# A change to a kernel

A Trainium2 kernel in raw Bass. Each change is traced through the code before it is run; then its result is given, and at the end why.

## The inputs

From the reference program:

~~~python
kernel_name = 'mk_flamingo_gated_d2_seqx_r8_4b49d9'
~~~

The reference program's inputs, by name, type and shape:

~~~text
x: float32 [8, 128, 128]
ctx_1024: float32 [8, 128, 128]
g_xattn: float32 [2]
g_ffn: float32 [2]
L0_xattn_wq: float32 [128, 128]
L0_xattn_bq: float32 [128]
L0_xattn_wk: float32 [128, 128]
L0_xattn_bk: float32 [128]
L0_xattn_wv: float32 [128, 128]
L0_xattn_bv: float32 [128]
L0_xattn_wo: float32 [128, 128]
L0_xattn_bo: float32 [128]
L0_ffn_Wg: float32 [16, 128]
L0_ffn_W1: float32 [16, 128, 128]
L0_ffn_b1: float32 [16, 128]
L0_ffn_W2: float32 [16, 128, 128]
L0_ffn_b2: float32 [16, 128]
L0_ffn_W3: float32 [16, 128, 128]
L0_ffn_b3: float32 [16, 128]
L1_xattn_Wq: float32 [128, 128]
L1_xattn_bq: float32 [128]
L1_xattn_Wk: float32 [128, 128]
L1_xattn_bk: float32 [128]
L1_xattn_Wv: float32 [128, 128]
L1_xattn_bv: float32 [128]
L1_ffn_weight: float32 [128, 128]
L1_ffn_aux_weight1: float32 [128, 128]
L1_ffn_aux_weight2: float32 [128, 128]
L1_ffn_bias: float32 [128]
~~~

## The kernel

This version passes the check below. Parts that the changes do not touch are left out, as marked.

~~~python
import numpy as np
import concourse.bass as bass
from concourse import mybir
from contextlib import ExitStack
F32 = mybir.dt.float32
F32R = mybir.dt.float32r
BF16 = mybir.dt.bfloat16
F16 = mybir.dt.float16
U32 = mybir.dt.uint32
ALU = mybir.AluOpType
ACT = mybir.ActivationFunctionType
AX = mybir.AxisListType.X
P = 128
D = 128
B = 8
HALVES = 2
HB = B // HALVES
HT = HB * P
T = B * P
H = 16
HD = D // H
E = 16
G = 4
EG = E // G
EPS = 1e-5
ROUTE_SCALE = 2.5
BIG = 3.0e38
TAKEN = 3.3e38
A_WK, A_WQ, A_ID, A_COL = 0, D, 2 * D, 3 * D
A_W = 3 * D + 4
(W_V, W_O, W_Q1, W_K1, W_F, W_A1, W_A2, W_G, W_LOW) = (0, 256, 384, 512, 640, 768, 896, 1024, 1024 + E)
B_W = W_LOW + G * G
Q_PARTS = (0, 0, 0, 1, 1, 2)
K_PARTS = (0, 1, 2, 0, 1, 0)
MAX_ROW = HD * len(Q_PARTS)
TWO_ONES = 0x3F803F80
GROUPS = 4
GH = H // GROUPS
NG = B * GROUPS
ST_LAG = 9
AV_LAG = ST_LAG + 3
VC = 3 * HD + 1
RING = 4
SETS = (range(0, HB), range(HB, HB + 2), range(HB + 2, B))
STEPS = NG + AV_LAG + GROUPS
EARLY = 2
CHUNKS = ((0, 2), (2, 5), (5, 10), (10, 16))
STEP_EXP = 42
STEP_N2 = 32
HRING = 4
WEB = 4
AHEAD = 2
def flamingo(nc, x, ctx_t, w_a, w_b, rows, gates, b2, w_big, b_cols, out):
    scale0 = float(HD) ** -0.5
    scale1 = float(D) ** -0.5
    web_dram = nc.dram_tensor("web_dram", [E, T], F32, kind="Internal").ap()
    stack = ExitStack()
    with stack:
        def sb(name, shape, dt=F32):
            return stack.enter_context(nc.sbuf_tensor(name, shape, dt))
        def sem(name):
            return stack.enter_context(nc.semaphore(name))
        def set_seqs(k):
            return slice(SETS[k].start, SETS[k].stop)
        def set_tok(k):
            return slice(SETS[k].start * P, SETS[k].stop * P)
        def set_cols(k):
            return slice(0, len(SETS[k]) * P)
        def norm_range(norm, k):
            return seqs_range(k) if norm <= 2 else SETS[k]
        def flat(ap):
            return ap.rearrange("p b t -> p (b t)")
        x0 = sb("x0", [P, B, D])
        x1 = sb("x1", [P, B, D])
        x2 = x0
        x3 = x1
        xn = sb("xn", [P, B, D])
        xn_t = sb("xn_t", [P, T])
        xh = sb("xh", [P, T], F32R)
        xl = sb("xl", [P, T], F32R)
        ctx_sb = sb("ctx_sb", [P, T])
        wa = sb("wa", [P, A_W])
        wb = sb("wb", [P, B_W])
        row_sb = sb("row_sb", [P, 4 * D])
        ones_row = sb("ones_row", [1, P])
        gate_sb = sb("gate_sb", [P, 4])
        tg = sb("tg", [P, 4])
        b2_sb = sb("b2_sb", [E, D])
        b2_twice = sb("b2_twice", [E, D])
        wh = sb("wh", [P, E, 3 * D], F32R)
# ... lines 91 to 125 left out
        with ExitStack() as first:
            def once(name, shape, dt=F32):
                return first.enter_context(nc.sbuf_tensor(name, shape, dt))
            pe = once("pe", [P, RING, GH * P])
            pe_free = flat(pe[:, :, :]).bitcast(BF16)
            parts = [once(f"parts{n}", [P, 3, HT], BF16) for n in range(2)]
            parts += [pe_free[:, n * 3 * HT:(n + 1) * 3 * HT].rearrange("p (s t) -> p s t", s=3) for n in range(2)]
            p1 = once("p1", [P, RING, GH * P], F16)
            p2 = once("p2", [P, RING, GH * P], F16)
        hh = sb("hh", [P, HRING, HT], F32R)
        hl = sb("hl", [P, HRING, HT], F32R)
        qs_free = qs[:, :, :].rearrange("p h t -> p (h t)").bitcast(F32)
        a1, th, uu, h0 = (qs_free[:, n * T:(n + 1) * T].rearrange("p (s t) -> p s t", s=2) for n in range(4))
        web, hw = (qs_free[:, n * T:(n + 2) * T].rearrange("p (s t) -> p s t", s=4) for n in (4, 6))
        ks_free = ks[:, :, :].rearrange("p h t -> p (h t)").bitcast(F32)
        y_t, q1_t, pr, pr_t, fft, x4 = (ks_free[:, n * T:(n + 1) * T] for n in range(6))
        pr, pr_t, fft, x4 = (t.rearrange("p (b t) -> p b t", b=B) for t in (pr, pr_t, fft, x4))
        w_first = ctx_sb[:, 0:EARLY * 3 * D].rearrange("p (e w) -> p e w", e=EARLY)
        w_rest = ks_free[:, 0:(E - EARLY) * 3 * D].rearrange("p (e w) -> p e w", e=E - EARLY)
        negm1 = sb("negm1", [P, 2, B])
        den1 = sb("den1", [P, 2, B])
        ps = stack.enter_context(nc.psum_tensor("ps", [P, 8, 512], F32))
        ident = wa[:, A_ID:A_ID + P]
        x_in, ctx_in = ([sem(f"{n}_in{h}") for h in range(HALVES)] for n in ("x", "ctx"))
        wa_in, wb_in, row_in, gate_in, b2_in, bcol_in = (
            sem(n) for n in ("wa_in", "wb_in", "row_in", "gate_in", "b2_in", "bcol_in"))
        rows_in = [sem(f"rows_in{n}") for n in range(4)]
        negm_in = [sem(f"negm_in{n}") for n in range(2)]
        web_in = [sem(f"web_in{n}") for n in range(WEB)]
        raw_in = [sem(f"raw_in{n}") for n in range(len(CHUNKS))]
        wt_out = sem("wt_out")
        out_done = sem("out_done")
# ... lines 158 to 164 left out
        v_proj, v_evac, v_bias, v_part1, v_rest, v_part2, v_done = (
            sem(n) for n in ("v_proj", "v_evac", "v_bias", "v_part1", "v_rest", "v_part2", "v_done"))
        k1_proj, k1_evac, wf_mm, wf_evac, tg_ready, identb_ready, xb_ready, bcol_ready = (
            sem(n) for n in ("k1_proj", "k1_evac", "wf_mm", "wf_evac", "tg_ready", "identb_ready", "xb_ready",
                             "bcol_ready"))
        s_ready, max_done, negm_ready, t_ready, t_evac = (
            sem(n) for n in ("s_ready", "max_done", "negm_ready", "t_ready", "t_evac"))
        st_ready, exp_done, p2_pool, p2_vec, av_done = (
            sem(n) for n in ("st_ready", "exp_done", "p2_pool", "p2_vec", "av_done"))
        o_done, o_proj, x1_done = (sem(n) for n in ("o_done", "o_proj", "x1_done"))
        x_split, gate_mm, gate_evac, gate_exp, wts_ready, wts_tr, wt_evac, b2_ready, b2_mm, low_done = (
            sem(n) for n in ("x_split", "gate_mm", "gate_evac", "gate_exp", "wts_ready", "wts_tr", "wt_evac",
                             "b2_ready", "b2_mm", "low_done"))
# ... lines 178 to 184 left out
        def wait(eng, s, count):
            if not isinstance(count, int) or count > 0:
                eng.wait_ge(s, count)
        def tok(b):
            return slice(b * P, (b + 1) * P)
        def half(h):
            return slice(h * HT, (h + 1) * HT)
        def seqs(h):
            return slice(h * HB, (h + 1) * HB)
        def seqs_range(h):
            return range(h * HB, (h + 1) * HB)
        def w_of(e):
            if isinstance(e, int) and e < EARLY:
                return w_first[:, e:e + 1, :]
            return w_rest[:, bass.ds(e - EARLY, 1), :]
        def by_vec(j):
            return j % GROUPS == GROUPS - 1
        def wait_p2(eng, j):
            if j >= 0:
                if by_vec(j):
                    eng.wait_ge(p2_vec, j // GROUPS + 1)
                else:
                    eng.wait_ge(p2_pool, j - j // GROUPS + 1)
        def t_before_negm(b):
            return b + max(0, b - 3)
        def t_before_o(b):
            return min(B, b + 4) + b
        NORMS = [(1, 0), (1, 1), (2, 0), (2, 1), (3, 0), (4, 0), (3, 1), (3, 2), (4, 1), (4, 2)]
        def norm_count(norm, h):
            return NORMS.index((norm, h)) + 1
        def stage_bank(stage, k):
            n = ("experts", "norm 3", "queries", "scores", "probabilities", "values", "norm 4", "last").index(stage)
            return (6, 0, 2)[k] + n % 2
        def norm_bank(norm, h):
            return 4 + h if norm == 1 else (0, 6)[h] if norm == 2 else stage_bank(f"norm {norm}", h)
        def gate_bank(h):
            return (1, 7)[h]
        def wts_bank(h):
            return (0, 6)[h]
        block = stack.enter_context(nc.Block())
        @block.sync
        def _(sp):
            x_t = x.rearrange("b t d -> t b d")
            sp.dma_start(x0[:, seqs(0), :], x_t[:, seqs(0), :]).then_inc(x_in[0], 16)
            sp.dma_start(wa[:, :], w_a).then_inc(wa_in, 16)
            sp.dma_start(x0[:, seqs(1), :], x_t[:, seqs(1), :]).then_inc(x_in[1], 16)
            for h in range(HALVES):
                sp.dma_start(ctx_sb[:, half(h)], ctx_t[:, half(h)]).then_inc(ctx_in[h], 16)
            sp.dma_start(wb[:, :], w_b).then_inc(wb_in, 16)
            sp.dma_start(row_sb[:, :], rows.partition_broadcast(P)).then_inc(row_in, 16)
            sp.dma_start(gate_sb[:, :], gates.partition_broadcast(P)).then_inc(gate_in, 16)
            for n in range(4):
                dst, terms = (qs, Q_PARTS) if n % 2 else (ks, K_PARTS)
                sp.wait_ge(pads, n + 1)
                for part, ready in enumerate((part1, part2, part3)):
                    sp.wait_ge(ready, n + 1)
                    for r, term in enumerate(terms):
                        if term == part:
                            sp.dma_start(dst[r * HD:(r + 1) * HD, :, half(n // 2)],
                                         parts[n][:, part, :]).then_inc(rows_in[n], 16)
            sp.dma_start(b2_sb[:, :], b2).then_inc(b2_in, 16)
            sp.dma_start(bcol[:, :, 1:3], b_cols).then_inc(bcol_in, 16)
            def bring_weights(c):
                lo, hi = CHUNKS[c]
                dst = w_first if c == 0 else w_rest[:, lo - EARLY:hi - EARLY, :]
                sp.dma_start(dst, w_big[:, lo:hi, :]).then_inc(raw_in[c], 16)
            sp.wait_ge(v_proj, 4)
            sp.wait_ge(k1_proj, 2)
            bring_weights(0)
            for b in range(B):
                sp.wait_ge(t_evac, t_before_negm(b) + 1)
                sp.dma_start(qs[MAX_ROW:MAX_ROW + 2, :, tok(b)], negm_rows[:, b % 2, :]).then_inc(negm_in[b % 2], 16)
            def store_weights(h):
                sp.wait_ge(wt_evac, h + 1)
                sp.dma_start(web_dram[:, half(h)], wt_t[:, half(h)]).then_inc(wt_out, 16)
                sp.wait_ge(wt_out, 16 * (h + 1))
            def spread(u, e, s, h):
                wait(sp, mult_done, u - (WEB - 1))
                sp.dma_start(web[:, s, :], web_dram[bass.ds(e, 1), half(h)].partition_broadcast(P))\
                    .then_inc(web_in[s], 16)
            sp.wait_ge(st_ready, NG)
            bring_weights(1)
            store_weights(0)
            for s in range(WEB):
                spread(s, s, s, 0)
            bring_weights(2)
            bring_weights(3)
            with sp.Fori(WEB, E - WEB + 1, WEB) as e:
                for s in range(WEB):
                    spread(e + s, e + s, s, 0)
            store_weights(1)
            with sp.Fori(0, E - WEB + 1, WEB) as e:
                for s in range(WEB):
                    spread(e + (E + s), e + s, s, 1)
            out_t = out.rearrange("b t d -> t b d")
            for k in range(len(SETS)):
                sp.wait_ge(x4_done, k + 1)
                sp.dma_start(out_t[:, set_seqs(k), :], x4[:, set_seqs(k), :]).then_inc(out_done, 16)
            sp.wait_ge(out_done, 16 * len(SETS))
        @block.gpsimd
        def _(pool):
            def root(norm, k):
                bs = norm_range(norm, k)
                pool.wait_ge(var_ready, norm_count(norm, k))
                pool.tensor_tensor(rstd[:, bs.start:bs.stop], var_eps[:, bs.start:bs.stop],
                                   minus_half[:, bs.start:bs.stop], ALU.pow).then_inc(rstd_ready, 1)
# ... lines 291 to 300 left out
            def add_bias(w, h):
                pool.wait_ge(v_evac, 2 * h + 2)
                v, bias = values[:, w, seqs(h), :], row_sb[:, (w + 1) * D:(w + 2) * D]
                pool.tensor_tensor(v, v, bias.unsqueeze(1).broadcast_to([P, HB, D]), ALU.add).then_inc(v_bias, 1)
            pool.wait_ge(row_in, 16)
            def values_rest(h):
                hv = slice(h * HB * H, (h + 1) * HB * H)
                vf = v0_flat[:, half(h)].rearrange("p (n d) -> p n d", d=HD)
                pool.wait_ge(v_part1, h + 1)
                pool.tensor_tensor(vf, vf, v_parts[:, hv, 2 * HD:3 * HD], ALU.subtract).then_inc(v_rest, 1)
            def values_third(h):
                hv = slice(h * HB * H, (h + 1) * HB * H)
                vf = v0_flat[:, half(h)].rearrange("p (n d) -> p n d", d=HD)
                pool.wait_ge(v_part2, h + 1)
                pool.tensor_tensor(v_parts[:, hv, 0:HD], vf, v_parts[:, hv, HD:2 * HD],
                                   ALU.subtract).then_inc(v_done, 1)
            def split13(e):
                pool.wait_ge(w_hi, e + 1)
                pool.tensor_tensor(wl[:, bass.ds(e, 1), 0:2 * D], w_of(e)[:, :, 0:2 * D],
                                   wh[:, bass.ds(e, 1), 0:2 * D].bitcast(F32), ALU.subtract).then_inc(w13_lo, 1)
# ... lines 321 to 324 left out
            for j in range(NG):
                if j == 5:
                    values_rest(1)
                if j == 7:
                    values_third(1)
                if j in (10, 13):
                    add_bias(1, (j - 10) // 3)
                if j == STEP_N2 - ST_LAG:
                    root(2, 0)
                if j in (NG - 6, NG - 2):
                    split13(0 if j == NG - 6 else 1)
                if not by_vec(j):
                    pool.wait_ge(exp_done, j + 1)
                    wait(pool, av_done, j - RING + 1)
                    pool.tensor_tensor(p2[:, j % RING, :], pe[:, j % RING, :], p1[:, j % RING, :],
                                       ALU.subtract).then_inc(p2_pool, 1)
            def weight(u, s, w):
                pool.wait_ge(web_in[w], (u - w) * (16 // WEB) + 16)
                pool.wait_ge(h0_done, u + 1)
                if not isinstance(u, int) or u >= HRING:
                    pool.wait_ge(lo_done[s], u - HRING + 2 - s)
                pool.tensor_tensor(hw[:, w, :], h0[:, s, :], web[:, w, :], ALU.mult).then_inc(mult_done, 1)
            def low_h(u, w):
                pool.wait_ge(hi_done, u + 1)
                pool.tensor_tensor(hl[:, w, :], hw[:, w, :], hh[:, w, :].bitcast(F32),
                                   ALU.subtract).then_inc(lo_done[1], 2)
            for u in range(2 * E):
                if EARLY <= u + AHEAD < E:
                    split13(u + AHEAD)
                if u >= 4 and u % 2 == 0:
                    low_h(u - 3, (u - 3) % HRING)
# ... lines 356 to 363 left out
        def _(act):
# ... lines 365 to 367 left out
            def first_part(n):
                col = A_COL + (1 - n % 2)
                act.wait_ge(proj_ready, n + 1)
                act.activation(parts[n][:, 0, :], ps[:, n, :], ACT.Identity, bias=wa[:, col:col + 1]).then_inc(part1, 1)
            def second_part(n):
                act.wait_ge(rest_ready, n + 1)
                act.activation(parts[n][:, 1, :], rest[:, n % 2, :], ACT.Copy).then_inc(part2, 1)
# ... lines 375 to 384 left out
            def values_out(n):
                act.wait_ge(v_proj, n + 1)
                act.activation(values[:, :, 2 * n:2 * n + 2, :],
                               ps[:, 6 + n % 2, :].rearrange("p (i w d) -> p w i d", i=2, w=2),
                               ACT.Copy).then_inc(v_evac, 1)
            def values_part(n, h):
                hv = slice(h * HB * H, (h + 1) * HB * H)
                act.wait_ge((v_bias, v_rest)[n], h + 1)
                act.activation(v_parts[:, hv, (2 - n) * HD:(3 - n) * HD],
                               v0_flat[:, half(h)].rearrange("p (n d) -> p n d", d=HD),
                               ACT.Copy).then_inc((v_part1, v_part2)[n], 1)
            values_out(0)
            values_out(1)
            for h in range(HALVES):
                act.wait_ge(k1_proj, h + 1)
                act.activation(k1_t[:, half(h)], ps[:, 4 + h, :], ACT.Identity,
                               bias=wa[:, A_COL + 3:A_COL + 4]).then_inc(k1_evac, 1)
            values_out(2)
            values_out(3)
            def norm_out(norm, k):
                bs = norm_range(norm, k)
                columns, src = slice(bs.start * P, bs.stop * P), ps[:, norm_bank(norm, k), 0:len(bs) * P]
                act.wait_ge(xn_tr, norm_count(norm, k))
                if norm == 2:
                    act.activation(xh[:, columns], src, ACT.Copy)
                act.activation(xn_t[:, columns], src, ACT.Copy).then_inc(xn_t_ready, 1)
            def gate_exponential(h):
                act.wait_ge(gate_evac, h + 1)
                act.activation(sg[:, seqs(h), :], raw[:, seqs(h), :], ACT.Exp, scale=-1.0).then_inc(gate_exp, 1)
            def high_w(e):
                if isinstance(e, int):
                    act.wait_ge(raw_in[[e < hi for lo, hi in CHUNKS].index(True)], 16)
                act.activation(wh[:, bass.ds(e, 1), :], w_of(e), ACT.Copy).then_inc(w_hi, 1)
            def high_h(u):
                w = u % HRING
                act.wait_ge(mult_done, u + 1)
                wait(act, w2_done, u - (HRING - 1))
                act.activation(hh[:, w, :], hw[:, w, :], ACT.Copy).then_inc(hi_done, 1)
            def first_product(u, e, s):
                act.wait_ge(a_ready, u + 1)
                wait(act, h0_done, u - 1)
                act.activation(a1[:, s, :], ps[:, s, :], ACT.Identity,
                               bias=bcol[:, bass.ds(e, 1), 1:2].rearrange("p e o -> p (e o)"))
                act.activation(th[:, s, :], ps[:, s, :], ACT.Tanh, scale=0.5,
                               bias=bcol[:, bass.ds(e, 1), 0:1].rearrange("p e o -> p (e o)")).then_inc(act_t, 1)
            for step in range(STEPS):
# ... lines 431 to 439 left out
                if step in (2, 3):
                    n = step - 2
                    act.wait_ge(wf_mm, n + 1)
                    act.activation(wf[:, n, :], ps[:, 7, 0:D], ACT.Copy).then_inc(wf_evac, 1)
                if step == 16:
                    act.wait_ge(bcol_in, 16)
                    act.activation(bcol[:, :, 0:1], bcol[:, :, 1:2], ACT.Copy, scale=0.5).then_inc(bcol_ready, 1)
                    act.wait_ge(b2_in, 16)
                    act.activation(b2_twice[:, :], b2_sb[:, :], ACT.Copy, scale=2.0).then_inc(b2_ready, 1)
                if step == STEP_N2 + 2:
                    norm_out(2, 0)
                if step == STEP_N2 + 4:
                    gate_exponential(0)
                if step in (STEP_EXP - 6, STEP_EXP - 4):
                    high_w(0 if step == STEP_EXP - 6 else 1)
                j = step - ST_LAG
                if j == 0:
                    act.wait_ge(rows_in[2], 16 * len(K_PARTS))
                    act.wait_ge(rows_in[3], 16 * len(Q_PARTS))
                if 0 <= j < NG:
                    act.wait_ge(st_ready, j + 1)
                    wait_p2(act, j - RING)
                    act.activation(pe[:, j % RING, :], ps[:, 2 + j % 2, :], ACT.Exp, scale=scale0)
                    wait(act, av_done, j - RING + 1)
# ... lines 464 to 470 left out
                        act.activation(negm_rows[:, b % 2, :], ps[0:2 * H, 6, 0:P // 2].bitcast(BF16),
                                       ACT.Copy).then_inc(t_evac, 1)
                    b = step // GROUPS - 4
                    if 0 <= b < B:
                        act.wait_ge(t_ready, t_before_o(b) + 1)
                        wait(act, o_proj, b - 1)
                        act.activation(o_t[:, b % 2, :], ps[:, 6, 0:P], ACT.Copy).then_inc(t_evac, 1)
                if step in (STEP_EXP + 1, STEP_EXP + 3):
                    u = (step - STEP_EXP - 1) // 2
                    high_w(u + AHEAD)
                    first_product(u, u, u)
            def y_out(k):
                h, first = divmod(SETS[k].start, HB)
                act.wait_ge(w2_done, E * (h + 1))
                act.activation(y_t[:, set_tok(k)], ps[:, 4 + h, first * P:(first + len(SETS[k])) * P],
                               ACT.Copy).then_inc(y_evac, 1)
            def queries(k):
                act.wait_ge(q1_mm, k + 1)
                act.activation(q1_t[:, set_tok(k)], ps[:, stage_bank("queries", k), set_cols(k)], ACT.Identity,
                               bias=wa[:, A_COL + 2:A_COL + 3]).then_inc(q1_evac, 1)
            def exponentials(k):
                act.wait_ge(negm1_done, k + 1)
                for i, b in enumerate(SETS[k]):
                    e = act.activation(pr[:, b, :], ps[:, stage_bank("scores", k), tok(i)], ACT.Exp, scale=scale1,
                                       bias=negm1[:, 1, b:b + 1], accum_out=den1[:, 0, b:b + 1])
                e.then_inc(p_done, 1)
            def last_tanh(k):
                act.wait_ge(f_mm, k + 1)
                act.activation(flat(fft[:, set_seqs(k), :]), ps[:, stage_bank("last", k), set_cols(k)],
                               ACT.Tanh).then_inc(f_tanh, 1)
            for u in range(EARLY, 2 * E):
                if u + AHEAD < E:
                    high_w(u + AHEAD)
                if u >= 3:
                    high_h(u - 3)
                first_product(u, u % E, u % 2)
                if u == 4:
                    norm_out(2, 1)
                if u == 7:
                    gate_exponential(1)
                if u == E + 3:
                    y_out(0)
                if u == E + 9:
                    norm_out(3, 0)
                if u == E + 11:
                    queries(0)
# ... lines 517 to 536 left out
        def _(pe_):
            def norm_turn(norm, k):
                pe_.wait_ge(xn_ready, norm_count(norm, k))
                turn_sequences(norm_range(norm, k), norm_bank(norm, k))
            def gate_scores(h):
                pe_.wait_ge(xn_t_ready, norm_count(2, h))
                for i in range(HB):
                    m = pe_.matmul(ps[:, gate_bank(h), i * E:(i + 1) * E], xn_t[:, tok(h * HB + i)],
                                   wb[:, W_G:W_G + E], start=True, stop=True)
                m.then_inc(gate_mm, 1)
            def turn_weights(h):
                pe_.wait_ge(wts_ready, h + 1)
                pe_.wait_ge(low_done, h + 1)
                for i in range(HB):
                    t = pe_.transpose(ps[0:E, wts_bank(h), tok(i)], wts[:, h * HB + i, :], ident)
                t.then_inc(wts_tr, 1)
            def turn_sequences(bs, bank):
                for i, b in enumerate(bs):
                    t = pe_.transpose(ps[:, bank, tok(i)], xn[:, b, :], ident)
                t.then_inc(xn_tr, 1)
# ... lines 557 to 566 left out
            def project_values(n):
                wait(pe_, v_evac, n - 1)
                for i in range(2):
                    m = pe_.matmul(ps[:, 6 + n % 2, i * 2 * D:(i + 1) * 2 * D], ctx_sb[:, tok(2 * n + i)],
                                   wb[:, W_V:W_V + 2 * D], start=True, stop=True)
                m.then_inc(v_proj, 1)
            pe_.wait_ge(wb_in, 16)
            project_values(0)
            project_values(1)
            for h in range(HALVES):
                pe_.matmul(ps[:, 4 + h, :], wb[:, W_K1:W_K1 + D], ctx_sb[:, half(h)], start=True,
                           stop=True).then_inc(k1_proj, 1)
            def up(u):
                h, e = divmod(u, E)
                wait(pe_, w13_lo, min(u, E - 1) + 1)
                for bank, col, freed, ready in ((u % 2, 0, act_t, a_ready), (2 + u % 2, D, h0_done, c_ready)):
                    wait(pe_, freed, u - 1)
                    cols = slice(col, col + D)
                    pe_.matmul(ps[:, bank, :], wh[:, e, cols], xh[:, half(h)], start=True, stop=False)
                    pe_.matmul(ps[:, bank, :], wh[:, e, cols], xl[:, half(h)], start=False, stop=False)
                    pe_.matmul(ps[:, bank, :], wl[:, e, cols], xh[:, half(h)], start=False,
                               stop=True).then_inc(ready, 1)
            for step in range(STEPS):
                if step in (1, 2):
                    project_values(step + 1)
                if step == 3:
                    pe_.wait_ge(v_evac, 4)
                    pe_.matmul(ps[:, 7, 0:D], wb[:, W_A1:W_A1 + D], wb[:, W_A2:W_A2 + D], start=True,
                               stop=True).then_inc(wf_mm, 1)
                if step == 4:
                    pe_.wait_ge(wf_evac, 1)
                    pe_.matmul(ps[:, 7, 0:D], wb[:, W_F:W_F + D], wf[:, 0, :], start=True, stop=True).then_inc(wf_mm, 1)
                if step == STEP_N2 + 2:
                    pe_.wait_ge(max_done, NG)
                    norm_turn(2, 0)
                if step == STEP_N2 + 3:
                    gate_scores(0)
                if step == STEP_N2 + 8:
                    turn_weights(0)
                j = step
                if j < NG:
                    b, g = divmod(j, GROUPS)
                    if j % (GROUPS * HB) == 0:
                        for n in (0, 1):
                            pe_.wait_ge(rows_in[2 * (b // HB) + n], 16 * len(Q_PARTS))
                    if j == 0:
                        pe_.wait_ge(rest_ready, 2)
# ... lines 614 to 619 left out
                if j == 0:
                    pe_.wait_ge(rest_ready, 4)
                if 0 <= j < NG:
                    b, g = divmod(j, GROUPS)
                    if g == 0:
# ... lines 625 to 631 left out
                if 0 <= j < NG:
# ... lines 633 to 637 left out
                    if g == 0:
                        wait(pe_, o_done, b - 1)
                    wait_p2(pe_, j)
                    for i in range(GH):
# ... lines 642 to 647 left out
                if step % GROUPS == 1:
# ... lines 649 to 658 left out
                    if 0 <= b < B:
                        pe_.wait_ge(o_done, b + 1)
                        wait(pe_, t_evac, t_before_o(b))
                        pe_.transpose(ps[:, 6, 0:P], o_nat[:, b % 2, :], ident).then_inc(t_ready, 1)
# ... lines 663 to 665 left out
                        pe_.wait_ge(t_evac, t_before_o(b) + 1)
                        if b == 0:
                            pe_.wait_ge(wf_evac, 2)
                        wait(pe_, x1_done, b)
                        pe_.matmul(ps[:, 7, 0:D], o_t[:, b % 2, :], wb[:, W_O:W_O + D], start=True,
                                   stop=True).then_inc(o_proj, 1)
                if step in (STEP_EXP, STEP_EXP + 2):
                    if step == STEP_EXP:
                        pe_.wait_ge(low_done, 1)
                        pe_.wait_ge(wt_evac, 1)
                        pe_.wait_ge(exp_done, NG)
                    up((step - STEP_EXP) // 2)
            def down(u):
                h, e = divmod(u, E)
                pe_.wait_ge(lo_done[u % 2], u + 2 - u % 2)
                wait(pe_, w2_lo, min(u, E - 1) + 1)
                y = ps[:, 4 + h, :]
                cols = slice(2 * D, 3 * D)
                pe_.matmul(y, wh[:, e, cols], hh[:, u % HRING, :], start=False, stop=False, skip_group_check=True)
                pe_.matmul(y, wh[:, e, cols], hl[:, u % HRING, :], start=False, stop=False, skip_group_check=True)
                pe_.matmul(y, wl[:, e, cols], hh[:, u % HRING, :], start=False, stop=True,
                           skip_group_check=True).then_inc(w2_done, 1)
            def open_sum(h):
                pe_.wait_ge(wt_evac, h + 1)
                pe_.matmul(ps[:, 4 + h, :], b2_twice[:, :], wt_t[:, half(h)], start=True, stop=True).then_inc(b2_mm, 1)
            def y_back(k):
                pe_.wait_ge(y_evac, k + 1)
                for i, b in enumerate(SETS[k]):
                    t = pe_.transpose(ps[:, stage_bank("experts", k), tok(i)], y_t[:, tok(b)], ident)
                t.then_inc(y_tr, 1)
            def queries(k):
                pe_.wait_ge(xn_t_ready, norm_count(3, k))
                pe_.matmul(ps[:, stage_bank("queries", k), set_cols(k)], wb[:, W_Q1:W_Q1 + D], xn_t[:, set_tok(k)],
                           start=True, stop=True).then_inc(q1_mm, 1)
            def scores(k):
                pe_.wait_ge(q1_evac, k + 1)
                for i, b in enumerate(SETS[k]):
                    m = pe_.matmul(ps[:, stage_bank("scores", k), tok(i)], q1_t[:, tok(b)], k1_t[:, tok(b)],
                                   start=True, stop=True)
                m.then_inc(s1_mm, 1)
            def turn_probabilities(k):
                pe_.wait_ge(p_done, k + 1)
                for i, b in enumerate(SETS[k]):
                    t = pe_.transpose(ps[:, stage_bank("probabilities", k), tok(i)], pr[:, b, :], ident)
                t.then_inc(p_tr, 1)
            def by_values(k):
                pe_.wait_ge(p_evac, k + 1)
                for i, b in enumerate(SETS[k]):
                    m = pe_.matmul(ps[:, stage_bank("values", k), tok(i)], pr_t[:, b, :], v1[:, b, :],
                                   start=True, stop=True)
                m.then_inc(av1_mm, 1)
            def last_product(k):
                bank = ps[:, stage_bank("last", k), :]
                pe_.wait_ge(var_ready, norm_count(4, k))
                pe_.matmul(bank[:, set_cols(k)].rearrange("p (b d) -> p b d", d=D), ones_row[:, :],
                           row_sb[0:1, 3 * D:4 * D].unsqueeze(1).broadcast_to([1, len(SETS[k]), D]), start=True,
                           stop=True)
                pe_.wait_ge(xn_t_ready, norm_count(4, k))
                for i, b in enumerate(SETS[k]):
                    m = pe_.matmul(bank[:, tok(i)], xn_t[:, tok(b)], wf[:, 1, :], start=False, stop=True,
                                   skip_group_check=True)
                m.then_inc(f_mm, 1)
            pe_.wait_ge(o_done, B)
            pe_.wait_ge(b2_ready, 1)
            open_sum(0)
            for u in range(EARLY, 2 * E):
                if u == E:
                    pe_.wait_ge(low_done, 2)
                up(u)
                if u >= HRING:
                    down(u - HRING)
                if u == 4:
                    pe_.wait_ge(x1_done, B)
                    norm_turn(2, 1)
                if u == 6:
# ... lines 741 to 778 left out
        def _(dve):
            chain = [0]
            def link(ins):
                chain[0] += 1
                ins.then_inc(vec, 1)
                dve.wait_ge(vec, chain[0])
            def statistics(src, bs):
                for b in bs:
                    s = dve.bn_stats(stats[:, b, :], src[:, b, :])
                link(s)
                for b in bs:
                    s = dve.bn_aggr(mv[:, b, :], stats[:, b, :])
                link(s)
                dve.tensor_scalar(var_eps[:, bs.start:bs.stop], mv[:, bs.start:bs.stop, 1:2]
                                  .rearrange("p b o -> p (b o)"), EPS, None, ALU.add).then_inc(var_ready, 1)
            def scaled(src, bs):
                for b in bs:
                    s = dve.tensor_scalar(xn[:, b, :], src[:, b, :], mv[:, b, 0:1], rstd[:, b:b + 1], ALU.subtract,
                                          ALU.mult)
                return s
            def normalise(norm, k, src):
                dve.wait_ge(rstd_ready, norm_count(norm, k))
                scaled(src, norm_range(norm, k)).then_inc(xn_ready, 1)
            def norm_low(h):
                dve.wait_ge(xn_t_ready, norm_count(2, h))
                dve.tensor_tensor(xl[:, half(h)], ps[:, norm_bank(2, h), :], xh[:, half(h)].bitcast(F32),
                                  ALU.subtract).then_inc(low_done, 1)
            def gate_out(h):
                dve.wait_ge(gate_mm, h + 1)
                dve.tensor_copy(raw[:, seqs(h), :], ps[:, gate_bank(h), 0:HB * E].rearrange("p (b e) -> p b e", b=HB))\
                    .then_inc(gate_evac, 1)
            def compare_groups(h):
                r, g = raw[:, seqs(h), :], gmax[:, seqs(h), :]
                dve.memset(cand[:, seqs(h), 0:4], BIG)
                dve.wait_ge(gate_evac, h + 1)
                link(dve.tensor_reduce(g.rearrange("p b g -> p (b g)"), r.rearrange("p b (g e) -> p (b g) e", g=G), AX,
                                       ALU.max))
                mine = g.unsqueeze(3).broadcast_to([P, HB, G, G])
                other = g.unsqueeze(2).broadcast_to([P, HB, G, G])
                dve.tensor_tensor(cmp_a[:, seqs(h)], other, mine, ALU.is_gt)
                link(dve.tensor_tensor(cmp_b[:, seqs(h)], other, mine, ALU.is_ge))
            def rank_groups(h):
                above, level, place = cmp_a[:, seqs(h)], cmp_b[:, seqs(h)], rank[:, seqs(h), :]
                before = wb[:, W_LOW:W_LOW + G * G].rearrange("p (g o) -> p g o", g=G).unsqueeze(1)\
                    .broadcast_to([P, HB, G, G])
                link(dve.tensor_tensor(level, level, before, ALU.mult))
                link(dve.tensor_tensor(above, above, level, ALU.max))
                link(dve.tensor_reduce(place, above, AX, ALU.add))
            def candidates(h):
                r, place = raw[:, seqs(h), :], rank[:, seqs(h), :]
                link(dve.tensor_scalar(place, place, 2.0, -BIG, ALU.is_ge, ALU.mult))
                link(dve.tensor_tensor(cand[:, seqs(h), 4:4 + E].rearrange("p b (g e) -> p b g e", g=G),
                                       r.rearrange("p b (g e) -> p b g e", g=G),
                                       place.unsqueeze(3).broadcast_to([P, HB, G, EG]), ALU.add))
                for b in seqs_range(h):
                    m = dve.max(top8[:, b, :], cand[:, b, :])
                link(m)
            def mark_chosen(h):
                for b in seqs_range(h):
                    m = dve.match_replace(left[:, b, :], top8[:, b, :], cand[:, b, :], TAKEN)
                link(m)
            def sigmoids(h):
                sig = sg[:, seqs(h)]
                dve.wait_ge(gate_exp, h + 1)
                link(dve.tensor_scalar(sig, sig, 1.0, None, ALU.add))
                link(dve.reciprocal(sig, sig))
            def share(h):
                sig, chosen, w, total = (t[:, seqs(h)] for t in (sg, left, wts, wsum))
                link(dve.scalar_tensor_tensor(w, chosen[:, :, 4:4 + E], (BIG + TAKEN) / 2, sig, ALU.is_ge, ALU.mult))
                link(dve.tensor_reduce(total, w, AX, ALU.add))
                link(dve.reciprocal(total, total))
                link(dve.tensor_scalar(total, total, ROUTE_SCALE / 2, None, ALU.mult))
                dve.tensor_tensor(w, w, total.unsqueeze(2).broadcast_to([P, HB, E]), ALU.mult).then_inc(wts_ready, 1)
            def weights_out(h):
                dve.wait_ge(wts_tr, h + 1)
                dve.tensor_copy(wt_t[:, half(h)], ps[0:E, wts_bank(h), :]).then_inc(wt_evac, 1)
            def low_h(u):
                w = u % HRING
                dve.wait_ge(hi_done, u + 1)
                dve.tensor_tensor(hl[:, w, :], hw[:, w, :], hh[:, w, :].bitcast(F32),
                                  ALU.subtract).then_inc(lo_done[u % 2], 2)
            def product(u):
                e, s = u % E, u % 2
                dve.wait_ge(act_t, u + 1)
                dve.scalar_tensor_tensor(uu[:, s, :], th[:, s, :], 1.0, a1[:, s, :], ALU.add,
                                         ALU.mult).then_inc(vec_u, 1)
                if u < E:
                    split2(e)
                dve.wait_ge(c_ready, u + 1)
                wait(dve, mult_done, u - 1)
                dve.wait_ge(vec_u, u + 1)
                dve.scalar_tensor_tensor(h0[:, s, :], ps[:, 2 + s, :], bcol[:, e, 2:3], uu[:, s, :], ALU.add,
                                         ALU.mult).then_inc(h0_done, 1)
            def split2(e):
                dve.wait_ge(w_hi, e + 1)
                dve.tensor_tensor(wl[:, bass.ds(e, 1), 2 * D:3 * D], w_of(e)[:, :, 2 * D:3 * D],
                                  wh[:, bass.ds(e, 1), 2 * D:3 * D].bitcast(F32), ALU.subtract).then_inc(w2_lo, 1)
# ... lines 876 to 890 left out
            dve.wait_ge(tg_ready, 1)
            dve.scalar_tensor_tensor(x0[:, :, :], row_sb[:, 0:D].unsqueeze(1).broadcast_to([P, B, D]), tg[:, 0:1],
                                     x0[:, :, :], ALU.mult, ALU.add).then_inc(xb_ready, 1)
            for step in range(STEPS):
                if step == STEP_N2:
                    dve.wait_ge(x1_done, HB)
                    statistics(x1, seqs_range(0))
                if step == STEP_N2 + 1:
                    normalise(2, 0, x1)
                if step == STEP_N2 + 3:
                    norm_low(0)
                if step == STEP_N2 + 4:
                    gate_out(0)
                if step == STEP_N2 + 5:
                    compare_groups(0)
                    rank_groups(0)
                if step == STEP_N2 + 6:
                    candidates(0)
                    mark_chosen(0)
                if step == STEP_N2 + 7:
                    sigmoids(0)
                    share(0)
                if step == STEP_N2 + 9:
                    weights_out(0)
                if step in (STEP_EXP + 1, STEP_EXP + 3):
                    u = (step - STEP_EXP - 1) // 2
                    product(u)
                j = step
                if j < NG:
                    b, g = divmod(j, GROUPS)
                    dve.wait_ge(s_ready, j + 1)
                    m = dve.tensor_reduce(negm[:, b % 2, g * GH:(g + 1) * GH],
                                          ps[:, j % 2, :].rearrange("p (i k) -> p i k", i=GH), AX, ALU.max,
                                          negate=True)
                    m.then_inc(max_done, 1)
                    if g == GROUPS - 1:
                        dve.wait_ge(max_done, j + 1)
                        wait(dve, t_ready, t_before_negm(b - 2) + 1 if b >= 2 else 0)
                        link(dve.tensor_copy(negm_parts[:, b % 2, 0:H], negm[:, b % 2, :]))
                        dve.tensor_tensor(negm_parts[:, b % 2, H:2 * H], negm[:, b % 2, :], negm_parts[:, b % 2, 0:H],
                                          ALU.subtract).then_inc(negm_ready, 1)
                j = step - ST_LAG - 1
                if 0 <= j < NG and by_vec(j):
                    dve.wait_ge(exp_done, j + 1)
                    wait(dve, av_done, j - RING + 1)
                    dve.tensor_tensor(p2[:, j % RING, :], pe[:, j % RING, :], p1[:, j % RING, :],
                                      ALU.subtract).then_inc(p2_vec, 1)
                if step % GROUPS == 0:
                    b = step // GROUPS - 4
                    if 0 <= b < B:
                        dve.wait_ge(av_done, GROUPS * (b + 1))
                        wait(dve, t_ready, t_before_o(b - 2) + 1 if b >= 2 else 0)
                        o = ps[:, 4 + b % 2, 0:H * VC].rearrange("p (h v) -> p h v", h=H)
                        dve.tensor_reduce(o_sum[:, b % 2, :].rearrange("p (h d) -> p h d", h=H),
                                          o[:, :, 0:3 * HD].rearrange("p h (t d) -> p h d t", t=3), AX, ALU.add)
                        link(dve.reciprocal(den[:, b % 2, :], o[:, :, 3 * HD:VC].rearrange("p h v -> p (h v)")))
                        dve.tensor_tensor(o_nat[:, b % 2, :].rearrange("p (h d) -> p h d", h=H),
                                          o_sum[:, b % 2, :].rearrange("p (h d) -> p h d", h=H),
                                          den[:, b % 2, :].unsqueeze(2).broadcast_to([P, H, HD]),
                                          ALU.mult).then_inc(o_done, 1)
                if step % GROUPS == 3:
                    b = step // GROUPS - 4
# ... lines 953 to 957 left out
            def after_experts(k):
                dve.wait_ge(y_tr, k + 1)
                link(dve.scalar_tensor_tensor(flat(x2[:, set_seqs(k), :]), ps[:, stage_bank("experts", k), set_cols(k)],
                                              tg[:, 2:3], flat(x1[:, set_seqs(k), :]), ALU.mult, ALU.add))
                statistics(x2, SETS[k])
            def maxima(k):
                dve.wait_ge(s1_mm, k + 1)
                link(dve.tensor_reduce(negm1[:, 0, set_seqs(k)],
                                       ps[:, stage_bank("scores", k), set_cols(k)].rearrange("p (b k) -> p b k", k=P),
                                       AX, ALU.max, negate=True))
                dve.tensor_scalar(negm1[:, 1, set_seqs(k)], negm1[:, 0, set_seqs(k)], scale1, None,
                                  ALU.mult).then_inc(negm1_done, 1)
            def probabilities_out(k):
                dve.wait_ge(p_tr, k + 1)
                dve.tensor_copy(flat(pr_t[:, set_seqs(k), :]),
                                ps[:, stage_bank("probabilities", k), set_cols(k)]).then_inc(p_evac, 1)
                link(dve.reciprocal(den1[:, 1, set_seqs(k)], den1[:, 0, set_seqs(k)]))
                link(dve.tensor_scalar(den1[:, 1, set_seqs(k)], den1[:, 1, set_seqs(k)], tg[:, 1:2], None, ALU.mult))
            def after_attention(k):
                dve.wait_ge(av1_mm, k + 1)
                for i, b in enumerate(SETS[k]):
                    m = dve.scalar_tensor_tensor(x3[:, b, :], ps[:, stage_bank("values", k), tok(i)],
                                                 den1[:, 1, b:b + 1], x2[:, b, :], ALU.mult, ALU.add)
                link(m)
                statistics(x3, SETS[k])
            def result(k):
                dve.wait_ge(f_tanh, k + 1)
                dve.scalar_tensor_tensor(x4[:, set_seqs(k), :], fft[:, set_seqs(k), :], tg[:, 3:4],
                                         x3[:, set_seqs(k), :], ALU.mult, ALU.add).then_inc(x4_done, 1)
            dve.wait_ge(x1_done, B)
            statistics(x1, seqs_range(1))
            for u in range(EARLY, 2 * E):
                if u >= 3 and u % 2:
                    low_h(u - 3)
                product(u)
                if u == 2:
                    normalise(2, 1, x1)
                if u == 5:
                    norm_low(1)
                if u == 6:
                    gate_out(1)
# ... lines 999 to 1039 left out
def kernel(**inputs):
# ... lines 1041 to 1043 left out
    def by_depth(a):
        return a.reshape(H, HD, -1).transpose(1, 0, 2).reshape(D, -1)
# ... lines 1046 to 1065 left out
    for name in arrays:
        arrays[name] = np.ascontiguousarray(arrays[name])
        args.append(nc.dram_tensor(name, arrays[name].shape, F32, kind="ExternalInput").ap())
    args.append(nc.dram_tensor("out", (B, P, D), F32, kind="ExternalOutput").ap())
# ... lines 1070 to 1073 left out
~~~

## The check

Each version is built for the chip and then run in the instruction-level simulator with its race detector on. The run must end, and the outputs must be finite and agree with the reference within bounds. A version can fail by a data race, a semaphore race, a deadlock, NaN or inf, wrong values, a read of memory that it has not written, or a refusal by the build. The simulator fills memory that was never written with NaN and refuses most reads of bytes that still belong to an earlier tile. The race detector takes semaphore waits and drains, with what follows from them, as order. Queue order serves between TensorE's matmuls and transposes, except in the row-tile case below; on another engine it does not order a compute instruction's write after an earlier compute instruction's read, whatever the distance. It also counts as data races, when nothing orders them, two engines on one PSUM bank and 32-partition quadrant, reads included; two matmuls from different row tiles of one tiling mode into one bank and quadrant; and two Pool instructions in which different Q7 cores both read or both write the same 16 partitions, the cores being counted from each operand's start partition. A wait on an engine's compute instruction covers its earlier compute instructions. Most reads of SBUF or PSUM bytes last written under another tensor's name are refused, padding included.

## Change 1, to the kernel above

~~~diff
--- before.py
+++ after.py
@@ -41,11 +41,14 @@
 AV_LAG = ST_LAG + 3
 VC = 3 * HD + 1
 RING = 4
+LOW_GROUPS = (15, 19, 24, 28)
 SETS = (range(0, HB), range(HB, HB + 2), range(HB + 2, B))
 STEPS = NG + AV_LAG + GROUPS
-EARLY = 2
-CHUNKS = ((0, 2), (2, 5), (5, 10), (10, 16))
+EARLY = 4
+CHUNKS = ((0, 4), (4, 7), (7, 11), (11, 16))
+STARTED = 2
 STEP_EXP = 42
+HIGH_STEPS = (20, 24, 28, 32)
 STEP_N2 = 32
 HRING = 4
 WEB = 4
@@ -78,7 +81,8 @@
         xn_t = sb("xn_t", [P, T])
         xh = sb("xh", [P, T], F32R)
         xl = sb("xl", [P, T], F32R)
-        ctx_sb = sb("ctx_sb", [P, T])
+        w_first = sb("w_first", [P, EARLY, 3 * D])
+        ctx_sb = flat(w_first[:, :, :])[:, 0:T]
         wa = sb("wa", [P, A_W])
         wb = sb("wb", [P, B_W])
         row_sb = sb("row_sb", [P, 4 * D])
@@ -140,7 +144,6 @@
         ks_free = ks[:, :, :].rearrange("p h t -> p (h t)").bitcast(F32)
         y_t, q1_t, pr, pr_t, fft, x4 = (ks_free[:, n * T:(n + 1) * T] for n in range(6))
         pr, pr_t, fft, x4 = (t.rearrange("p (b t) -> p b t", b=B) for t in (pr, pr_t, fft, x4))
-        w_first = ctx_sb[:, 0:EARLY * 3 * D].rearrange("p (e w) -> p e w", e=EARLY)
         w_rest = ks_free[:, 0:(E - EARLY) * 3 * D].rearrange("p (e w) -> p e w", e=E - EARLY)
         negm1 = sb("negm1", [P, 2, B])
         den1 = sb("den1", [P, 2, B])
@@ -220,7 +223,7 @@
         def gate_bank(h):
             return (1, 7)[h]
         def wts_bank(h):
-            return (0, 6)[h]
+            return (4, 6)[h]
         block = stack.enter_context(nc.Block())
         @block.sync
         def _(sp):
@@ -246,7 +249,7 @@
             sp.dma_start(bcol[:, :, 1:3], b_cols).then_inc(bcol_in, 16)
             def bring_weights(c):
                 lo, hi = CHUNKS[c]
-                dst = w_first if c == 0 else w_rest[:, lo - EARLY:hi - EARLY, :]
+                dst = w_first[:, :, :] if c == 0 else w_rest[:, lo - EARLY:hi - EARLY, :]
                 sp.dma_start(dst, w_big[:, lo:hi, :]).then_inc(raw_in[c], 16)
             sp.wait_ge(v_proj, 4)
             sp.wait_ge(k1_proj, 2)
@@ -331,8 +334,8 @@
                     add_bias(1, (j - 10) // 3)
                 if j == STEP_N2 - ST_LAG:
                     root(2, 0)
-                if j in (NG - 6, NG - 2):
-                    split13(0 if j == NG - 6 else 1)
+                if j in LOW_GROUPS:
+                    split13(LOW_GROUPS.index(j))
                 if not by_vec(j):
                     pool.wait_ge(exp_done, j + 1)
                     wait(pool, av_done, j - RING + 1)
@@ -446,12 +449,12 @@
                     act.activation(bcol[:, :, 0:1], bcol[:, :, 1:2], ACT.Copy, scale=0.5).then_inc(bcol_ready, 1)
                     act.wait_ge(b2_in, 16)
                     act.activation(b2_twice[:, :], b2_sb[:, :], ACT.Copy, scale=2.0).then_inc(b2_ready, 1)
-                if step == STEP_N2 + 2:
+                if step == STEP_N2 + 3:
                     norm_out(2, 0)
-                if step == STEP_N2 + 4:
+                if step == STEP_N2 + 6:
                     gate_exponential(0)
-                if step in (STEP_EXP - 6, STEP_EXP - 4):
-                    high_w(0 if step == STEP_EXP - 6 else 1)
+                if step in HIGH_STEPS:
+                    high_w(HIGH_STEPS.index(step))
                 j = step - ST_LAG
                 if j == 0:
                     act.wait_ge(rows_in[2], 16 * len(K_PARTS))
@@ -477,7 +480,6 @@
                         act.activation(o_t[:, b % 2, :], ps[:, 6, 0:P], ACT.Copy).then_inc(t_evac, 1)
                 if step in (STEP_EXP + 1, STEP_EXP + 3):
                     u = (step - STEP_EXP - 1) // 2
-                    high_w(u + AHEAD)
                     first_product(u, u, u)
             def y_out(k):
                 h, first = divmod(SETS[k].start, HB)
@@ -498,12 +500,12 @@
                 act.wait_ge(f_mm, k + 1)
                 act.activation(flat(fft[:, set_seqs(k), :]), ps[:, stage_bank("last", k), set_cols(k)],
                                ACT.Tanh).then_inc(f_tanh, 1)
-            for u in range(EARLY, 2 * E):
-                if u + AHEAD < E:
-                    high_w(u + AHEAD)
+            for u in range(STARTED, 2 * E):
                 if u >= 3:
                     high_h(u - 3)
                 first_product(u, u % E, u % 2)
+                if EARLY <= u + AHEAD < E:
+                    high_w(u + AHEAD)
                 if u == 4:
                     norm_out(2, 1)
                 if u == 7:
@@ -596,12 +598,13 @@
                 if step == 4:
                     pe_.wait_ge(wf_evac, 1)
                     pe_.matmul(ps[:, 7, 0:D], wb[:, W_F:W_F + D], wf[:, 0, :], start=True, stop=True).then_inc(wf_mm, 1)
-                if step == STEP_N2 + 2:
+                if step == STEP_N2 + 3:
                     pe_.wait_ge(max_done, NG)
                     norm_turn(2, 0)
-                if step == STEP_N2 + 3:
+                if step == STEP_N2 + 5:
                     gate_scores(0)
-                if step == STEP_N2 + 8:
+                if step == STEP_N2 + 11:
+                    pe_.wait_ge(o_done, B - 1)
                     turn_weights(0)
                 j = step
                 if j < NG:
@@ -672,7 +675,7 @@
                 if step in (STEP_EXP, STEP_EXP + 2):
                     if step == STEP_EXP:
                         pe_.wait_ge(low_done, 1)
-                        pe_.wait_ge(wt_evac, 1)
+                        pe_.wait_ge(gate_evac, 1)
                         pe_.wait_ge(exp_done, NG)
                     up((step - STEP_EXP) // 2)
             def down(u):
@@ -728,7 +731,7 @@
             pe_.wait_ge(o_done, B)
             pe_.wait_ge(b2_ready, 1)
             open_sum(0)
-            for u in range(EARLY, 2 * E):
+            for u in range(STARTED, 2 * E):
                 if u == E:
                     pe_.wait_ge(low_done, 2)
                 up(u)
@@ -897,24 +900,24 @@
                     statistics(x1, seqs_range(0))
                 if step == STEP_N2 + 1:
                     normalise(2, 0, x1)
-                if step == STEP_N2 + 3:
+                if step == STEP_N2 + 4:
                     norm_low(0)
-                if step == STEP_N2 + 4:
+                if step == STEP_N2 + 5:
                     gate_out(0)
-                if step == STEP_N2 + 5:
                     compare_groups(0)
+                if step == STEP_N2 + 6:
                     rank_groups(0)
-                if step == STEP_N2 + 6:
+                if step == STEP_N2 + 7:
                     candidates(0)
+                if step == STEP_N2 + 8:
                     mark_chosen(0)
-                if step == STEP_N2 + 7:
                     sigmoids(0)
+                if step == STEP_N2 + 9:
                     share(0)
-                if step == STEP_N2 + 9:
+                if step == STEP_N2 + 11:
                     weights_out(0)
                 if step in (STEP_EXP + 1, STEP_EXP + 3):
-                    u = (step - STEP_EXP - 1) // 2
-                    product(u)
+                    product((step - STEP_EXP - 1) // 2)
                 j = step
                 if j < NG:
                     b, g = divmod(j, GROUPS)
@@ -986,7 +989,7 @@
                                          x3[:, set_seqs(k), :], ALU.mult, ALU.add).then_inc(x4_done, 1)
             dve.wait_ge(x1_done, B)
             statistics(x1, seqs_range(1))
-            for u in range(EARLY, 2 * E):
+            for u in range(STARTED, 2 * E):
                 if u >= 3 and u % 2:
                     low_h(u - 3)
                 product(u)
~~~

### Trace

1. The hunks in order.
 - Constants: `LOW_GROUPS`, `HIGH_STEPS` and `STARTED = 2` are new. `EARLY` goes 2→4, and `CHUNKS` is recut at 4, 7, 11.
 - `w_first` becomes an SBUF tensor [128, 4, 384], and `ctx_sb` a view of its first 1024 columns. `w_rest` covers 12 experts of `ks_free`.
 - `wts_bank(0)` goes 0→4.
 - SP: `bring_weights(0)` fills all of `w_first`.
 - Pool: `split13(0..3)` at j = 15, 19, 24, 28.
 - ACT: `norm_out(2, 0)` at step 35, `gate_exponential(0)` at 38, `high_w(0..3)` at 20, 24, 28, 32. Later `high_w` calls follow `first_product`, and the loop starts at `STARTED`.
 - PE: `norm_turn` at 35, `gate_scores` at 37, `turn_weights` at 43 with a new `o_done` wait. Before `up(0)`, `wt_evac` is replaced by `gate_evac`.
 - DVE: gate work is spread over steps 36 to 43, and the loop starts at `STARTED`.

2. Shapes and names. `w_first` is 4·384 = 1536 floats per partition, so `[:, 0:T]` with T = 1024 fits. `flat` is defined above it and its pattern accepts three dims. `w_of(e)` takes e = 0..3 from `w_first` and e = 4..15 from `w_rest[e - 4]`. The chunks land at `w_rest` 0:3, 3:7 and 7:12, which equals 12 experts. 12·384 = 4608 floats lie within `ks_free`, whose views reach 6144. `high_w(4)` picks chunk 1 by `e < hi`, since 4 < 7; `high_w(3)` picks chunk 0. These agree.

3. Does the chunk 0 DMA overwrite context still in use? SP waits `v_proj >= 4` and `k1_proj >= 2` before it. The printed readers of `ctx_sb` are PE matmuls: the value projections, n = 3 last at step 2, and k1. A wait on a PE instruction covers earlier ones, so first-layer projections issued earlier on PE are covered too. No printed instruction reads context after that. Both uses have the same tensor name, and columns 1024..1535 are first written by this DMA.

4. Space grows by 1536·4 − 1024·4 = 2048 bytes per partition. Lines 91 to 125, with many allocations, are left out, so the total cannot be formed. This remains an open risk.

5. Early weight splits: can Pool block attention for ever? `split13(0)` at j = 15 waits `w_hi >= 1`, from ACT step 20. ACT step 20 comes after exponential j = 10 and needs only `raw_in[0]`, which SP issues before its `negm` loop. j = 19 needs `w_hi` 2 (ACT step 24, after exponential 14). j = 24 needs 3 (step 28, after exponential 18). j = 28 needs 4 (step 32, after exponential 22). Pool has by then passed 14, 18, 23, 27, which need exponentials of at least those numbers. None of those ACT steps depends on the Pool work behind the split: `wait_p2(act, j - RING)` reaches only to j−4. No cycle. `wh` is its own tensor. `wl`'s declaration is left out.

6. The norm 2 chain. DVE step 32 gives `var_ready`, Pool's `root` at j = 23 gives `rstd_ready`, and DVE step 33 gives `xn_ready`. PE step 35 waits `max_done >= 32`, so bank 0 has no score read outstanding, then transposes. ACT step 35 reads bank 0 and increments `xn_t_ready`. DVE step 36 reads bank 0 after that wait and increments `low_done`. PE step 37 writes gate scores to bank 1, whose score reads `max_done` also covered. DVE step 37 `gate_out` waits `gate_mm`. ACT step 38 waits `gate_evac`, and DVE step 40 waits `gate_exp`. Each wait points to the same or an earlier step. PE reaches step 37 needing AV up to j = 24, whose ring waits lie earlier. No cycle appears.

7. Splitting the gate functions. `compare_groups` ends in a `link`, and that wait covers the earlier unlinked `cmp_a`. `rank_groups` at 38 ends linked, as do `candidates` at 39, `mark_chosen` at 40, and `sigmoids` at 40. `share` at 41 reads `left` and `sg` after those waits. `vec` is numbered in issue order, so moving calls keeps `chain[0]` consistent.

8. Bank 4 for the weights. Attention output b uses bank 4 + b%2, so b = 6 is bank 4's last, AV j = 24..27 at PE steps 36..39. DVE step 40 reads it and increments `o_done` to 7. PE step 43 waits `o_done >= B - 1` = 7 before transposing. b = 7 uses bank 5. DVE `weights_out` at 43 reads bank 4 after `wts_tr`. `open_sum(0)`, the next bank 4 writer, waits `wt_evac >= 1` and starts fresh. The read and both writes are ordered.

9. The removed `wt_evac` wait before `up(0)`. What did it protect? Bank 0 held the transposed weights, now in bank 4. Bank 0's other readers from `norm_turn` on are `norm_out` and `norm_low`; `low_done >= 1` covers the latter, and the former through `xn_t_ready`. Bank 1, used by `up(1)` at 44, is read by `gate_out`, covered by `gate_evac >= 1`. Banks 2 and 3 are covered by `exp_done >= NG`. `xh` and `xl` are covered by `low_done`, and `wl[0]`, `wh[0]` by `w13_lo >= 1`. Nothing is lost.

10. Is there a cycle at steps 42 to 45? PE 42 needs DVE 39 and ACT 41. PE 43 needs DVE 41 and `o_done` 7. DVE 41 also makes p2 for j = 31, waiting `av_done` 28 from PE 39. DVE 43 needs PE 43's transpose, which precedes that step's AV, then `act_t` 1 from ACT 43, which needs `a_ready` 1 from PE 42. `product(0)` needs no `mult_done`. It progresses.

11. Expert loop, first trips. ACT u = 2 runs `first_product(2)`, then `high_w(4)`, giving `w_hi` 5. `first_product(2)` needs `up(2)`: `w13_lo` 3, already present, plus `act_t` and `h0_done` of 1. Pool at u = 2 waits `w_hi` 5 for `split13(4)`, then `up(4)` gets `w13_lo` 5. Middle, u = 8: Pool needs `w_hi` 11 from ACT trip 8, behind `first_product(8)`. That needs `up(8)`, with `w13_lo` 9 from Pool trip 6; PE before it ran `down(3)`. `low_h(5)` on Pool follows the split, and nothing up to `up(8)` needs it. The last `high_w(15)` is at u = 13. From u = 4 on, DVE `split2(u)` needs `w_hi` u+1 from ACT trip u−2. No cycle. Counts stay one per expert. Pool lines 356 to 363 are partly left out.

12. Reuse of `ks_free`. Chunk 1 comes after `st_ready >= NG`, so PE's reads of `ks` are over. `y_out(0)` overwrites `w_rest` columns after `w2_done` 16, which follows `w2_lo` and `w13_lo` of 16. `hh` over the old `pe` bytes is first written at u = 3, after `first_product(2)`, whose matmul follows every AV on PE. DVE and Pool reads of `pe` precede those AVs by `wait_p2`.

13. Weighing. No printed line gives a fault. The riskiest new access is the weight transpose into bank 4, closed by `pe_.wait_ge(o_done, B - 1)`. Next is `up(0)` without `wt_evac`, closed by `gate_evac` and `low_done`. The remaining doubt is the 2 KiB growth and the unseen declaration of `wl`. The forecast is that it passes.

Verdict before the run: it passes the check (chance of passing: 82 in 100).

### Result

The version passed the check.

## Why change 1 passed

A near version failed with a data race:

~~~text
RaceCondition: Single-core race (core 0)
WRITE(p2) without proper synchronization with prior op WRITE(w_first) that updates raw_in0 to 16, but this WRITE only waited on raw_in0 >= 0. The prior op is SDMA packets on HWDGE queue of SP (qSPDynamicHW) engines 0,1,2,3,4,5,6,7,8,9,10,11,12,13,14,15 (#34 on engine 0).
Prior Instruction I-102 :  SP DMACopy out=[dt.float32@w_first_set:[[1536, 128], [1, 1536]]] in=[dt.float32@w_big_set:[[6144, 128], [1, 1536]]] queue=qSPDynamicHW mode=Copy oob_is_err=True cce_op=AluOpType.bypass single_packet=False ant_dge_precooked=True  update:S[raw_in0]+=16
[cut]
~~~

From that version to this one:

~~~diff
--- before.py
+++ after.py
@@ -82,5 +82,6 @@
         xh = sb("xh", [P, T], F32R)
         xl = sb("xl", [P, T], F32R)
-        ctx_sb = sb("ctx_sb", [P, T])
+        w_first = sb("w_first", [P, EARLY, 3 * D])
+        ctx_sb = flat(w_first[:, :, :])[:, 0:T]
         wa = sb("wa", [P, A_W])
         wb = sb("wb", [P, B_W])
@@ -144,5 +145,4 @@
         y_t, q1_t, pr, pr_t, fft, x4 = (ks_free[:, n * T:(n + 1) * T] for n in range(6))
         pr, pr_t, fft, x4 = (t.rearrange("p (b t) -> p b t", b=B) for t in (pr, pr_t, fft, x4))
-        w_first = sb("w_first", [P, EARLY, 3 * D])
         w_rest = ks_free[:, 0:(E - EARLY) * 3 * D].rearrange("p (e w) -> p e w", e=E - EARLY)
         negm1 = sb("negm1", [P, 2, B])
@@ -252,4 +252,6 @@
                 dst = w_first[:, :, :] if c == 0 else w_rest[:, lo - EARLY:hi - EARLY, :]
                 sp.dma_start(dst, w_big[:, lo:hi, :]).then_inc(raw_in[c], 16)
+            sp.wait_ge(v_proj, 4)
+            sp.wait_ge(k1_proj, 2)
             bring_weights(0)
             for b in range(B):
~~~

The riskiest spot is where the early load of experts 0 to 3 lands. `bring_weights(0)` runs on SP before attention ends, so its bytes must be free of attention's buffers.

Here `w_first = sb("w_first", [P, EARLY, 3 * D])` stands before `with ExitStack() as first:`. It is live while `p1` and `p2` are allocated and cannot share bytes with them. Its first 1024 columns do share bytes with `ctx_sb`, under one tensor name. `sp.wait_ge(v_proj, 4)` and `sp.wait_ge(k1_proj, 2)` hold the DMA until the PE matmuls that read context are done, and each wait covers earlier PE instructions.

The near version declared `w_first` after `first` had closed, so the allocator could hand it the released bytes. By the printed sizes (released memory refilled in order), `hh` and `hl` take 16384 bytes and `w_first` takes 16384 to 22528. `p2` lay at 18432 to 22528. The message names that pair: WRITE(`p2`) against the DMA WRITE(`w_first`), with `raw_in0 >= 0` as the only wait. Leaving the `first` scope does not order anything at run time. The rule is the message's: a write to shared bytes needs proper synchronization with the earlier DMA, for instance by a wait on its semaphore or by what follows from such a wait. The Trainium skill's DMA page likewise makes the full completion count the sign that the data landed.

On a chip. No chip run of this version is shown, and a pass in the simulator leaves that open.

The trace in hindsight. The forecast was right. Step 3 decided most of it: the chunk 0 DMA against context, closed by the `v_proj` and `k1_proj` waits. It never asked whether `w_first` lay clear of `p1` and `p2`, the near version's fault.

Step 5 is false in "passed 14, 18, 23, 27, which need exponentials of at least those numbers". Groups 23 and 27 are `by_vec`, so Pool's last own groups there are 22 and 26. No cycle follows anyway.

The bank 4 wait in step 8 and the dropped `wt_evac` in step 9 hold on recount. Step 12 covers `hh` but not `hl`.

The result settles step 4's 2048 bytes of growth and step 5's unseen `wl`. Steps 3, 4, 5 and 11 touched left-out lines.

To carry over. When a prefetch is moved earlier or its buffer enlarged, check where the buffer is declared relative to scoped allocations: bytes taken from a closed scope still need run-time waits against that scope's users, and an alias needs waits on the old readers.
